# A change to a kernel

A Trainium2 kernel in raw Bass. Each change is traced through the code before it is run; then its result is given, and at the end why.

## The inputs

From the reference program:

~~~python
kernel_name = 'mk_decoder_preln_d2_seqx_r8_0bf1c4'
~~~

The reference program's inputs, by name, type and shape:

~~~text
x: float32 [2, 512, 128]
ctx_1024: float32 [2, 77, 128]
L0_attn_Wq: float32 [128, 128]
L0_attn_Wk: float32 [128, 128]
L0_attn_Wv: float32 [128, 256]
L0_attn_Wg: float32 [128, 256]
L0_attn_gk_w1: float32 [128, 16]
L0_attn_gk_w2: float32 [16, 128]
L0_attn_gk_b: float32 [128]
L0_attn_Wo: float32 [256, 128]
L0_attn_rms_w: float32 [64]
L0_xattn_in_proj_weight: float32 [384, 128]
L0_xattn_in_proj_bias: float32 [384]
L0_xattn_out_w: float32 [128, 128]
L0_xattn_out_b: float32 [128]
L0_ffn_ln1_weight: float32 [128]
L0_ffn_ln1_bias: float32 [128]
L0_ffn_ln2_weight: float32 [128]
L0_ffn_ln2_bias: float32 [128]
L0_ffn_qkv_weight: float32 [192, 128]
L0_ffn_proj_weight: float32 [128, 128]
L0_ffn_router_weight: float32 [8, 128]
L0_ffn_moe_w1: float32 [8, 128, 256]
L0_ffn_moe_w2: float32 [8, 256, 128]
L1_attn_wq: float32 [128, 1024]
L1_attn_wk: float32 [128, 1024]
L1_attn_wv: float32 [128, 1024]
L1_attn_wo: float32 [1024, 128]
L1_attn_rel_bias: float32 [32, 16]
L1_xattn_w_sim: float32 [384]
L1_xattn_b_sim: float32 [1]
L1_xattn_W_qv: float32 [512, 128]
L1_xattn_b_qv: float32 [128]
L1_ffn_W_in: float32 [128, 512]
L1_ffn_b_in: float32 [512]
L1_ffn_W_out: float32 [512, 128]
L1_ffn_b_out: float32 [128]
~~~

## The kernel

This version passes the check below. Parts that the changes do not touch are left out, as marked.

~~~python
from contextlib import ExitStack
import numpy as np
import concourse.bass as bass
from concourse import mybir
F32 = mybir.dt.float32
F16 = mybir.dt.float16
ALU = mybir.AluOpType
ACT = mybir.ActivationFunctionType
AX = mybir.AxisListType
P = 128
NT = 8
NG = 2
TG = 4
TOK = NT * P
S = TG * P
# ... lines 16 to 22 left out
XH, XD, XS = 16, 8, 77
XN = XH * XS
# ... lines 25 to 27 left out
GN = HG * XS
# ... lines 29 to 34 left out
ROWS = NT
BODY = 2 * ROWS
LAG = 6
RING = 4
FIRST_OUT = ROWS + LAG
# ... lines 40 to 42 left out
SIM_BANK = (1, 0)
# ... lines 44 to 52 left out
SPLIT_JOBS = 4
JOB_BANK = 7
FIRST_BANKS = (6, 7, 4, 5, 6, 7)
JOBS_FROM = 1
STRIP = 2 * S - P
NREL = 4 * P
# ... lines 59 to 65 stand in the diff
PRODUCTS = ((0, 0), (0, 1), (1, 0))
def offsets(parts):
    at, out = 0, {}
    for name, width in parts:
        out[name] = at
        at += width
    return out, at
ROW, NROW = offsets([("rms", GV), ("bv", P), ("out_b", P), ("b_qv", P), ("b_out", P), ("b_sim", 1)])
WA, NWA = offsets([("q", P), ("k", P), ("gk1", LR), ("vg", 2 * DV), ("o", 2 * P)])
WB, NWB = offsets([("in", 3 * P), ("out", P), ("ctxT", NG * XS), ("qkv", 192), ("proj", P), ("router", NE), ("qv", 4 * P)])
WC, NWC = offsets([("inT", F1), ("out", F1)])
CS, NCS = offsets([("ident", P), ("bd", DV), ("causal", CH), ("head16", XH), ("before", NE * NE)])
def build(nc, x, cols, rows, wa, gk2, wb, wc, ctx_rows, cst, spread, of_head, onehot, rel_bias, w1, w2, twqkv, two, out):
    bias_dram = nc.dram_tensor("bias_rows", [TH, P, NREL], F32, kind="Internal").ap()
    stack = ExitStack()
    with stack:
        def sb(name, shape, dtype=F32):
            return stack.enter_context(nc.sbuf_tensor(name, shape, dtype))
        def sem(name):
            return stack.enter_context(nc.semaphore(name))
        banks = stack.enter_context(nc.psum_tensor("bank", [P, 8, 512], F32))
        bank = [banks[:, i, :] for i in range(8)]
# ... lines 88 to 94 left out
        ctxr = sb("ctxr", [XS, NG, P])
        cs = sb("cs", [P, NCS])
        spr = sb("spr", [XS, GN])
# ... lines 98 to 101 left out
        ones = sb("ones", [P, P])
# ... lines 103 to 105 left out
        def row(name, n=P, parts=P):
            return rowp[0:parts, ROW[name]:ROW[name] + n]
        X = sb("X", [P, NT, P])
        XB = sb("XB", [P, NT, P])
        Y = sb("Y", [P, NT, P])
        Z = sb("Z", [P, NT, P])
        YT = sb("YT", [P, TOK])
# ... lines 113 to 118 stand in the diff
        KH = sb("KH", [P, NG * XS], F16)
        KX = sb("KX", [P, 2, NG, HG, XS], F16)
        halves = sb("halves", [P, XH // 2])
        inside = sb("inside", [P, HG])
        VX = sb("VX", [XS, NG, P])
# ... lines 124 to 167 left out
        with ExitStack() as held:
            def moe(name, shape, dtype=F32):
                return held.enter_context(nc.sbuf_tensor(name, shape, dtype))
            QT = moe("QT", [P, 2, TOK], F16)
            PX = moe("PX", [P, 2, XH, XS])
# ... lines 173 to 191 left out
            YM = moe("YM", [P, 2, TOK], F16)
            w1p = [moe(f"w1p{u}", [P, 2, FF], F16) for u in range(2)]
            w2p = [moe(f"w2p{u}", [P, 2, FF], F16) for u in range(2)]
            HF = PT[:, :, :, :].rearrange("p u c q -> p (u c) q")[:, 0:4, :]
            HID = [moe(f"HID{u}", [P, 2, 2, TOK], F16) for u in range(2)]
        with ExitStack() as held:
            def t5(name, shape, dtype=F32):
                return held.enter_context(nc.sbuf_tensor(name, shape, dtype))
            YP = t5("YP", [P, 2, TOK], F16)
            WP = [t5(f"WP{u}", [P, 2, 3 * P], F16) for u in range(2)]
            TQ = [t5(f"TQ{u}", [P, 2, TOK], F16) for u in range(2)]
            TK = [t5(f"TK{u}", [P, 2, TOK], F16) for u in range(2)]
# ... lines 204 to 208 left out
            PTO = t5("PTO", [P, 2, S])
            PTE = Z[:, :, :].rearrange("p (h t) c -> p h (t c)", h=2)
            CTX = t5("CTX", [P, PAIRS, TOK])
            RAW = YT[:, :].rearrange("p (r c) -> p r c", c=2 * P)
            WO = XB
# ... lines 214 to 220 stand in the diff
        arec = sb("arec", [P, NT])
        AST = sb("AST", [XS, NG, S])
        HQ = sb("HQ", [P, TOK])
        HP = sb("HP", [P, TOK])
        mrow = sb("mrow", [1, NG])
# ... lines 226 to 230 left out
        W0 = sb("W0", [P, NG, P])
# ... lines 232 to 239 left out
        names = """ld_x ld_cs ld_a ld_b ld_c ld_d bias_dma dve_c act_c qx_ready konst_ready
            ln_var ln_rstd ln_y ln_tp ln_yt x_done
# ... lines 242 to 248 left out
            rh_ready rj_mm rj_ready bs_mm m_ready as_sub as_exp as_ready ast_mm ast_ready hq_mm hq_copied hq_ready mt_mm mrow_ready mb_mm nm_ready eb_ready hb_mm w0_ready f_mm
            wq_ready wqt_mm win_ready ax_ready ax_mm am_one ab_mm sc_x_ready nr_ready yr_ready zs_ready zr_ready zt_mm zt_ready hm_mm ht_ready hq2_ready fo_mm st_out""".split()
        sm = {n: sem(n) for n in names}
        block = stack.enter_context(nc.Block())
        @block.sync
        def _(sp):
# ... lines 255 to 268 left out
            for c, at, chunk, first, n in head_of_pair():
                sp.dma_start(inhead[at:at + n, c, :], of_head[first:first + n, chunk * XH:chunk * XH + HG]).then_inc(sm["ld_d"], 16)
# ... lines 271 to 273 left out
            sp.dma_start(bias_dram, biasr[:, :].rearrange("h (o c) -> h o c", o=1).to_broadcast([TH, P, NREL])).then_inc(sm["bias_dma"], 16)
            sp.wait_ge(sm["bias_dma"], 48)
            sp.wait_ge(sm["x_done"], 2)
# ... lines 277 to 293 left out
            sp.wait_ge(sm["x_done"], 4)
# ... lines 295 to 300 left out
            for k, (first, n) in enumerate(OUT_PIECES):
                sp.wait_ge(sm["x_done"], 11 + k + 1)
                sp.dma_start(outr[:, first:first + n, :], X[:, first:first + n, :]).then_inc(sm["st_out"], 16)
# ... lines 304 to 309 left out
        def _(pool):
            gp = nc.gpsimd
            gp.memset(konst[:, 0:1], EPS).then_inc(sm["konst_ready"], 1)
            gp.memset(konst[:, 1:2], 1.0).then_inc(sm["konst_ready"], 1)
            gp.memset(reset[:, :], 1.0).then_inc(sm["konst_ready"], 1)
            pool.wait_ge(sm["konst_ready"], 3)
            gp.memset(reset[:, :].rearrange("p (c s) -> p c s", s=CH)[:, :, 0:1], 0.0).then_inc(sm["konst_ready"], 1)
# ... lines 317 to 322 stand in the diff
            gp.tensor_tensor(o, o, rmsc[:, :].to_broadcast([P, 2 * P]), ALU.mult).then_inc(sm["go_weight"], 1)
            pool.wait_ge(sm["konst_ready"], KONST)
            pool.wait_ge(sm["qs_ready"], 2)
            for h in range(GH):
                r = slice(GK * h, GK * h + GK)
                pool.wait_ge(sm["qx_ready"], GH + h)
                gp.tensor_copy(QX[r, TG:NT, h, :], QS[r, S:TOK].rearrange("p (t c) -> p t c", c=P)).then_inc(sm["qx_ready"], 1)
            pool.wait_ge(sm["qx_ready"], 2 * GH)
            def expand_keys(part):
                k = KB[:, :].rearrange("p (b o s) -> p b o s", b=NG, o=1).to_broadcast([P, NG, HG, XS])
                m = inside[:, :].rearrange("p (o h e) -> p o h e", o=1, e=1).to_broadcast([P, NG, HG, XS])
                gp.tensor_tensor(KX[:, part, :, :, :], k, m, ALU.mult).then_inc(sm["kx_ready"], 1)
            pool.wait_ge(sm["ld_cs"], 16)
            head = cs[:, CS["head16"]:CS["head16"] + XH]
            gp.tensor_tensor(halves[:, :], head[:, 0:XH // 2], head[:, XH // 2:XH], ALU.add).then_inc(sm["kx_ready"], 1)
            pool.wait_ge(sm["kx_ready"], 1)
            gp.tensor_tensor(inside[:, :], halves[:, 0:HG], halves[:, HG:2 * HG], ALU.add).then_inc(sm["kx_ready"], 1)
# ... lines 340 to 342 left out
            gp.tensor_tensor(KH[:, :], KB[:, :], ones[:, 0:1].to_broadcast([P, NG * XS]), ALU.mult).then_inc(sm["kx_ready"], 1)
            pool.wait_ge(sm["kx_ready"], 4)
            gp.tensor_tensor(KB[:, :], KB[:, :], KH[:, :], ALU.subtract).then_inc(sm["kx_ready"], 1)
# ... lines 346 to 348 left out
            for c, (_, n) in enumerate(PIECES):
                m = inhead[0:n, c, :].rearrange("p (h o) -> p h o", o=1).to_broadcast([n, HG, XD])
                gp.tensor_copy(HB[0:n, c, :].rearrange("p (h d) -> p h d", d=XD), m).then_inc(sm["vb_ready"], 1)
            def quantise_weights():
                pool.wait_ge(sm["ws_ready"], 1)
                w = WQ[:, :].rearrange("p (j d) -> p j d", d=P)
                by = scw[:, :].rearrange("p (j o) -> p j o", o=1).to_broadcast([P, 2 * FB, P])
                gp.tensor_tensor(w, wC[:, :].rearrange("p (j d) -> p j d", d=P), by, ALU.mult).then_inc(sm["wq_ready"], 1)
                pool.wait_ge(sm["wq_ready"], 1)
                gp.tensor_scalar(WQ[:, :], WQ[:, :], MAGIC, None, ALU.add).then_inc(sm["wq_ready"], 1)
                pool.wait_ge(sm["wq_ready"], 2)
                gp.tensor_scalar(WQ[:, :], WQ[:, :], MAGIC, 127.0, ALU.subtract, ALU.min).then_inc(sm["wq_ready"], 1)
                pool.wait_ge(sm["wq_ready"], 3)
                by = inw[:, FB:2 * FB].rearrange("p (j o) -> p j o", o=1).to_broadcast([P, FB, P])
                gp.tensor_tensor(w[:, FB:2 * FB, :], w[:, FB:2 * FB, :], by, ALU.mult).then_inc(sm["wq_ready"], 1)
            for g in range(NG):
                t = slice(TG * g, TG * g + TG)
                pool.wait_ge(sm["x_done"], 2 + g - 1)
                b = row("out_b").rearrange("p (o d) -> p o d", o=1).to_broadcast([P, TG, P])
                gp.tensor_tensor(XB[:, t, :], X[:, t, :], b, ALU.add).then_inc(sm["xb_ready"], 1)
            def split_weights(name, e, u):
                dst, w = {"w1": (w1p[u], w1s[u][:, :]), "w2": (w2p[u], w2s[u][:, :, :].rearrange("p c d -> p (c d)"))}[name]
                pool.wait_ge(sm[f"{name}_ld{u}"], (e - u) * 8 + 16)
                gp.tensor_tensor(dst[:, 0, :], w, ones[:, 0:1].to_broadcast([P, FF]), ALU.mult).then_inc(sm[f"{name}_split"], 1)
                pool.wait_ge(sm[f"{name}_split"], e * 2 + 1)
                gp.tensor_tensor(dst[:, 1, :], w, dst[:, 0, :], ALU.subtract).then_inc(sm[f"{name}_split"], 1)
# ... lines 375 to 378 left out
            for t in range(TG):
# ... lines 380 to 382 left out
                gp.tensor_copy(a, v).then_inc(sm["at_pool"], 1)
            for g in range(NG):
                t = slice(TG * g, TG * g + TG)
                pool.wait_ge(sm["h2_ready"], g + 1)
                gp.tensor_tensor(X[:, t, :], X[:, t, :], H2[:, t, :], ALU.add).then_inc(sm["xh_ready"], 1)
# ... lines 388 to 396 left out
            def strip_part(pair, u, part):
                h, n = part // 3, part % 3
                src = band[:, bass.ds(pair * 2 + h, 1), :].rearrange("p o c -> p (o c)")
                side = (STRIP - BAND) // 2
                if n == 0:
                    ins = gp.tensor_copy(strip[u][:, h, side:side + BAND], src)
                elif n == 1:
                    ins = gp.tensor_copy(strip[u][:, h, 0:side], src[:, 0:1].to_broadcast([P, side]))
                else:
                    ins = gp.tensor_copy(strip[u][:, h, side + BAND:STRIP], src[:, BAND - 1:BAND].to_broadcast([P, side]))
                ins.then_inc(sm["strip_ready"], 1)
            pool.wait_ge(sm["ld_band"], 16)
            for u in range(2):
                for part in range(6):
                    strip_part(u, u, part)
            def split_part(i, u, part):
                w = wqkv[u][:, :, :].rearrange("p n c -> p (n c)")
                if part == 0:
                    pool.wait_ge(sm[f"tw{u}"], (i + 1) * 16)
                    gp.tensor_tensor(WP[u][:, 0, :], w, ones[:, 0:1].to_broadcast([P, 3 * P]), ALU.mult).then_inc(sm["tw_split"], 1)
                else:
                    pool.wait_ge(sm["tw_split"], (i * 2 + u) * 2 + 1)
                    gp.tensor_tensor(WP[u][:, 1, :], w, WP[u][:, 0, :], ALU.subtract).then_inc(sm["tw_split"], 1)
            for u in range(2):
                for part in range(2):
                    split_part(0, u, part)
            pool.sem_inc(sm["ctt_ready"], RING)
            def t5_step(i, n, s, last):
                if on(s, 5, last):
# ... lines 426 to 431 left out
                    gp.tensor_tensor(dst, raw[:, 0:P], raw[:, P:2 * P], ALU.mult).then_inc(sm["ctt_ready"], 1)
                for u in range(2):
                    part = s - (LAG + 2 * u)
                    if part in (0, 1) and not last:
                        if part == 0:
                            pool.wait_ge(sm["pj_mm"], (i * 2 + u + 1) * JOBS)
                        split_part(i + 1, u, part)
                for u in range(2):
                    part = 2 * (s - (ROWS * (u + 1) + 2))
                    if 0 <= part < 6 and not last:
                        if part == 0:
                            pool.wait_ge(sm["ttr_ready"], (i * BODY + ROWS * (u + 1)) * 2)
                        strip_part(i * 2 + 2 + u, u, part)
                        strip_part(i * 2 + 2 + u, u, part + 1)
# ... lines 446 to 452 stand in the diff
                t = slice(TG * g, TG * g + TG)
                pool.wait_ge(sm["x_done"], 9 + 2 * g)
                b = row("b_out").rearrange("p (o d) -> p o d", o=1).to_broadcast([P, TG, P])
                gp.tensor_tensor(XB[:, t, :], X[:, t, :], b, ALU.add).then_inc(sm["xb_ready"], 1)
        @block.scalar
        def _(act):
# ... lines 459 to 465 left out
            def rstd_of(n, g):
                t = slice(TG * g, TG * g + TG)
                act.wait_ge(sm["ln_var"], nth_norm(n, g))
                link(sc.activation(lnv[:, t], mv[:, t, 1], ACT.Ln, bias=eps))
                sc.activation(rstd[:, t], lnv[:, t], ACT.Exp, scale=-0.5).then_inc(sm["ln_rstd"], 1)
            def take_yt(m, g, scale=None, bias=None):
                act.wait_ge(sm["ln_tp"], 2 * m + g + 1)
                dst = YT[:, S * g:S * g + S]
                if scale is None:
                    ins = sc.copy(dst, bank[6 + g][:, :])
                else:
                    ins = sc.activation(dst, bank[6 + g][:, :], ACT.Identity, bias=bias, scale=scale)
                ins.then_inc(sm["ln_yt"], 1)
            act.preload_act_table_set("natural_log_exp_and_others")
            act.wait_ge(sm["konst_ready"], 2)
# ... lines 481 to 487 left out
            for g in range(NG):
# ... lines 489 to 492 left out
                sc.activation(LA[:, c], LA[:, c], ACT.Ln, bias=one).then_inc(sm["l_ready"], 1)
            act.wait_ge(sm["ld_a"], 48)
            act.wait_ge(sm["vx_ready"], 1)
            sc.activation(KB[:, :], bank[7][:, 0:NG * XS], ACT.Identity, bias=col("bk")).then_inc(sm["kb_ready"], 1)
            act.wait_ge(sm["bias_mm"], 1)
            sc.copy(biasr[:, :], bank[6][0:TH, :]).then_inc(sm["bias_ready"], 1)
            act.wait_ge(sm["konst_ready"], KONST)
# ... lines 500 to 536 left out
            def query_high(g):
                act.wait_ge(sm["qt_mm"], g + 1)
                sc.activation(QT[:, 0, S * g:S * g + S], bank[(4, 7)[g]][:, :], ACT.Identity, bias=col("bq")).then_inc(sm["qt_hi"], 1)
# ... lines 540 to 589 left out
            for g in range(NG):
                c = slice(S * g, S * g + S)
                act.wait_ge(sm["ln_yt"], 6 + g + 1)
                sc.copy(YM[:, 0, c], YT[:, c]).then_inc(sm["ym_hi"], 1)
# ... lines 594 to 629 left out
            def rstd_tiles(count, first, n):
                t = slice(first, first + n)
                act.wait_ge(sm["ln_var"], count)
                link(sc.activation(lnv[:, t], mv[:, t, 1], ACT.Ln, bias=eps))
                sc.activation(rstd[:, t], lnv[:, t], ACT.Exp, scale=-0.5).then_inc(sm["ln_rstd"], 1)
            def take_tiles(k, first, n, b):
                act.wait_ge(sm["ln_tp"], 10 + k)
                sc.copy(YT[:, P * first:P * first + P * n], bank[b][:, 0:P * n]).then_inc(sm["ln_yt"], 1)
            def t5_step(i, n, s, last):
                def exponential(h):
# ... lines 640 to 642 left out
                    sc.activation(p, p, ACT.Exp, bias=nmx[:, r % RING, h:h + 1], scale=-1.0,
                                  accum_out=psm[:, r % RING, h:h + 1]).then_inc(sm["exp_ready"], 1)
                if on(s, 3, last):
# ... lines 646 to 650 left out
                if on(s, 1, last):
                    exponential(0)
                job = t5_job(s, last)
                if job:
                    j, u, ahead = job
                    high_part(i * 2 + ahead, j, u)
                if on(s, 1, last):
# ... lines 658 to 664 stand in the diff
                if last and s == FIRST_OUT + 7:
                    rstd_tiles(TAIL + 2, TG, TG - 1)
            t5_steps(act, t5_step)
            def similarity_exp(g):
                act.wait_ge(sm["as_sub"], g + 1)
                a = AS[:, TG * g:TG * g + TG, :]
                sc.activation(a, a, ACT.Exp).then_inc(sm["as_exp"], 1)
            def take_ast(g):
                act.wait_ge(sm["ast_mm"], g + 1)
                sc.copy(AST[:, g, :], bank[AST_BANK[g]][0:XS, :]).then_inc(sm["ast_ready"], 1)
            def maxima_exp(g):
                act.wait_ge(sm["nm_ready"], g + 1)
                sc.activation(eb[:, TG * g:TG * g + TG], M[:, TG * g:TG * g + TG], ACT.Exp, bias=nmb[:, g:g + 1]).then_inc(sm["eb_ready"], 1)
            def take_context(g):
                act.wait_ge(sm["hq_mm"], g + 1)
                sc.copy(HQ[:, S * g:S * g + S], bank[SIM_BANK[g]][:, :]).then_inc(sm["hq_copied"], 1)
# ... lines 681 to 693 left out
            for i in range(TG):
                ins = sc.activation(Y[:, i, :], X[:, i, :], ACT.Identity, bias=nmr[:, i:i + 1], scale=rstd[:, i:i + 1])
# ... lines 696 to 701 left out
            for g in range(NG):
                sc.activation(ZT[:, S * g:S * g + S], bank[SIM_BANK[g]][:, :], ACT.Identity, bias=konst[:, 2:3],
                              scale=scx[:, 0:1]).then_inc(sm["zr_ready"], 1)
            act.wait_ge(sm["sc_x_ready"], 1)
            for g in range(NG):
                for j in range(FB):
                    n = 4 * g + j
                    act.wait_ge(sm["hm_mm"], n + 1)
                    sc.activation(HT[:, j, S * g:S * g + S], bank[HID_BANK[n % 4]][:, :], ACT.Gelu, bias=col(f"bin{j}"),
                                  scale=sgel[:, j:j + 1]).then_inc(sm["ht_ready"], 1)
        @block.tensor
        def _(pe):
# ... lines 714 to 716 left out
            def keep_busy(b, n):
                for _ in range(n):
                    mm(bank[b][:, 2 * P:3 * P], ones[:, :], ones[:, :], start=True, stop=True)
# ... lines 720 to 731 left out
            def wB_(name, n, off=0):
                return wB[:, WB[name] + off:WB[name] + off + n]
# ... lines 734 to 736 left out
            for g in range(NG):
                pe.wait_ge(sm["ln_yt"], g + 1)
                mm(bank[4 + g][0:LR, :], wA_("gk1", LR), YT[:, S * g:S * g + S], start=True, stop=True).then_inc(sm["h1_mm"], 1)
# ... lines 740 to 743 left out
            mm(bank[7][:, 0:NG * XS], wB_("in", P, P), wB_("ctxT", NG * XS), start=True, stop=True).then_inc(sm["kv_x_mm"], 1)
# ... lines 745 to 747 left out
            for g in range(NG):
                c = slice(S * g, S * g + S)
                mm(bank[g][:, :], wA_("q", P), YT[:, c], start=True, stop=True)
                mm(bank[2 + g][:, :], wA_("k", P), YT[:, c], start=True, stop=True).then_inc(sm["qk_mm"], 1)
            pe.wait_ge(sm["bias_dma"], 32)
            mm(bank[6][0:TH, :], relb[:, :], oh[:, :], start=True, stop=True).then_inc(sm["bias_mm"], 1)
            pe.wait_ge(sm["konst_ready"], KONST)
# ... lines 755 to 757 left out
            for t in range(2):
                mm(bank[6 + t][:, :], YT[:, P * t:P * t + P], wA_("vg", 2 * DV), start=True, stop=True).then_inc(sm["vg_mm"], 1)
# ... lines 760 to 804 left out
            def gla_vg(t):
                pe.wait_ge(sm["vg_ready"], t - 1)
                mm(bank[6 + t % 2][:, :], YT[:, P * t:P * t + P], wA_("vg", 2 * DV), start=True, stop=True).then_inc(sm["vg_mm"], 1)
# ... lines 808 to 842 left out
            def queries(g):
                pe.wait_ge(sm["ln_yt"], 2 + g + 1)
                mm(bank[(4, 7)[g]][:, :], wB_("in", P), YT[:, S * g:S * g + S], start=True, stop=True).then_inc(sm["qt_mm"], 1)
# ... lines 846 to 859 left out
            def ctx_o(i):
                pe.wait_ge(sm["ct_ready"], i + 1)
                if i == TG:
                    pe.wait_ge(sm["x_done"], 2 + 1)
                mm(bank[7][:, P * (i % TG):P * (i % TG) + P], CT[:, i % 2, :], wB_("out", P), start=True, stop=True).then_inc(sm["co_mm"], 1)
# ... lines 865 to 881 left out
            for i in range(NT):
# ... lines 883 to 899 left out
                if i == 0:
                    pe.wait_ge(sm["x_done"], 2)
# ... lines 902 to 911 left out
            def qkv(g):
                pe.wait_ge(sm["ln_yt"], 4 + g + 1)
                for i in range(TG * g, TG * g + TG):
# ... lines 915 to 917 left out
                    mm(bank[i % 4][:, a:192], YT[:, P * i:P * i + P], wB_("qkv", 192 - a, a), start=True, stop=True).then_inc(sm["qkv_mm"], 1)
# ... lines 919 to 1006 left out
                    pe.wait_ge(sm["to_ready"], max(tile - 1, 1))
# ... lines 1008 to 1010 left out
            def tiles_t(count, tiles, b):
                pe.wait_ge(sm["ln_y"], count)
                for n, i in enumerate(tiles):
                    ins = tr(bank[b][:, P * n:P * n + P], Y[:, i, :])
                ins.then_inc(sm["ln_tp"], 1)
            def similarity(g, tiles):
                pe.wait_ge(sm["rh_ready"], 1)
                for i in tiles:
                    t = i - TG * g
                    ins = mm(bank[SIM_BANK[g]][:, XS * t:XS * t + XS], YT[:, P * i:P * i + P], RH[:, g, :],
                             start=False, stop=(t == TG - 1), skip_group_check=True)
                if t == TG - 1:
                    ins.then_inc(sm["bs_mm"], 1)
            pe.wait_ge(sm["tw_split"], 2)
            for j in range(SPLIT_JOBS):
                project(j, 0, FIRST_BANKS[j])
# ... lines 1027 to 1037 stand in the diff
                    if s == FIRST_OUT + 3:
                        pe.wait_ge(sm["ttr_ready"], PAIRS * ROWS * 2)
                        mm(bank[3][0:1, 0:NG * XS], col("ws2"), wB_("ctxT", NG * XS), start=True, stop=True).then_inc(sm["rj_mm"], 1)
                    if s == FIRST_OUT + 5:
                        tiles_t(TAIL + 1, range(TG), 2)
                if on(s, 0, last):
# ... lines 1044 to 1060 left out
                job = t5_job(s, last)
# ... lines 1062 to 1072 left out
                if on(s, 2, last):
# ... lines 1074 to 1083 left out
                if on(s, 4, last):
# ... lines 1085 to 1091 left out
                    for h in range(2):
                        mm(bank[6][TD * h:TD * h + TD, P:2 * P], rps[:, r % RING, h:h + 1].to_broadcast([P, TD]), ident, start=True, stop=True)
# ... lines 1094 to 1105 left out
            def maximum_rows(g):
                pe.wait_ge(sm["mrow_ready"], g + 1)
                mm(bank[MAX_BANK[g]][:, P:P + 1], ones[0:1, :], mrow[:, g:g + 1], start=True, stop=True).then_inc(sm["mb_mm"], 1)
            def attention_t(g):
                pe.wait_ge(sm["as_ready"], g + 1)
                for t in range(TG):
                    ins = tr(bank[AST_BANK[g]][0:XS, P * t:P * t + P], AS[:, TG * g + t, :])
                ins.then_inc(sm["ast_mm"], 1)
            def context_out(g):
                pe.wait_ge(sm["ast_ready"], g + 1)
                mm(bank[SIM_BANK[g]][:, :], ctxr[:, g, :], AST[:, g, :], start=True, stop=True).then_inc(sm["hq_mm"], 1)
            def weighted_rows(g):
                pe.wait_ge(sm["eb_ready"], g + 1)
                o = bank[MAX_BANK[g]]
                for t in range(TG * g, TG * g + TG):
                    mm(o[:, 2 * P:2 * P + 1], Y[:, t, :], eb[:, t:t + 1], start=(t % TG == 0), stop=(t % TG == TG - 1))
                mm(o[:, 2 * P + 8:2 * P + 8 + TG], ones[:, :], eb[:, TG * g:TG * g + TG], start=True, stop=True).then_inc(sm["hb_mm"], 1)
# ... lines 1123 to 1187 stand in the diff
                for j in range(FB):
                    n = 4 * g + j
# ... lines 1190 to 1196 stand in the diff
                for i in range(first, first + n):
                    for j in range(FB):
                        c = P * i
                        ins = mm(bank[(6, 6, 6, 6, 5, 5, 3, 3)[i]][:, P * (i % TG):P * (i % TG) + P], HT[:, j, c:c + P], WQ[:, F1 + P * j:F1 + P * j + P],
                                 start=(j == 0), stop=(j == FB - 1))
                if first >= 2:
                    ins.then_inc(sm["fo_mm"], 1)
        @block.vector
        def _(dve):
# ... lines 1206 to 1218 left out
            def norm_rows(n, g, src, dst):
                dve.wait_ge(sm["ln_rstd"], nth_norm(n, g))
                for i in range(TG * g, TG * g + TG):
                    ins = vv.tensor_scalar(dst[:, i, :], src[:, i, :], mv[:, i, 0:1], rstd[:, i:i + 1], ALU.subtract, ALU.mult)
# ... lines 1223 to 1229 left out
            def residual(g, src, b, stage, mult=None):
                t = slice(TG * g, TG * g + TG)
                o = bank[b][:, :].rearrange("p (t c) -> p t c", c=P)
                if mult is None:
                    ins = vv.tensor_tensor(X[:, t, :], o, src[:, t, :], ALU.add)
                else:
                    ins = vv.scalar_tensor_tensor(X[:, t, :], o, mult, src[:, t, :], ALU.mult, ALU.add)
                ins.then_inc(sm["x_done"], 1)
            norm(0, X, Y, lambda g: dve.wait_ge(sm["ld_x"], 32))
            dve.wait_ge(sm["ld_a"], 48)
            for g in range(NG):
                dve.wait_ge(sm["gl_mm"], g + 1)
                vv.tensor_scalar(U[:, S * g:S * g + S], bank[4 + g][:, :], col("gk_b"), None, ALU.add).then_inc(sm["u_ready"], 1)
# ... lines 1243 to 1246 left out
            vv.tensor_tensor(VX[:, :, :], bank[7][0:XS, 2 * P:4 * P].rearrange("p (b d) -> p b d", b=NG), bv, ALU.add).then_inc(sm["vx_ready"], 1)
            dve.wait_ge(sm["konst_ready"], KONST)
            for g in range(NG):
# ... lines 1250 to 1257 left out
                vv.tensor_tensor(GC[:, c].rearrange("p (k s) -> p k s", s=CH), g3, mid.to_broadcast([P, CB, CH]), ALU.subtract).then_inc(sm["g_ready"], 1)
# ... lines 1259 to 1297 left out
            def head_sums(g):
                dve.wait_ge(sm["sq_ready"], TG * g + TG)
                vv.tensor_reduce(SS[:, TG * GH * g:TG * GH * (g + 1)], SQ[:, TG * g:TG * g + TG, :].rearrange("p t (h d) -> p (t h) d", d=GV),
                                 AX.X, ALU.add).then_inc(sm["ss_ready"], 1)
# ... lines 1302 to 1319 left out
            def gla_residual(g):
                dve.wait_ge(sm["go_mm"], g + 1)
                residual(g, X, 6, 0)
                dve.wait_ge(sm["x_done"], g + 1)
# ... lines 1324 to 1365 left out
            def query_low(g):
                dve.wait_ge(sm["qt_hi"], g + 1)
                c = slice(S * g, S * g + S)
                vv.scalar_tensor_tensor(QT[:, 1, c], bank[(4, 7)[g]][:, :], col("bq"), QT[:, 0, c], ALU.add, ALU.subtract).then_inc(sm["qt_ready"], 1)
# ... lines 1370 to 1373 left out
            for i in range(NT):
                if i == NT - 1:
                    dve.wait_ge(sm["x_done"], 3)
# ... lines 1377 to 1397 left out
            dve.wait_ge(sm["x_done"], 4)
# ... lines 1399 to 1429 left out
            vv.tensor_tensor(AT[:, TG:NT, :], AT[:, TG:NT, :], A1[:, :, :], ALU.add).then_inc(sm["at_ready"], 1)
            def expert_input(g):
                t = slice(TG * g, TG * g + TG)
                dve.wait_ge(sm["pr_mm"], g + 1)
                vv.tensor_tensor(H2[:, t, :], bank[g][:, :].rearrange("p (t c) -> p t c", c=P), Y[:, t, :], ALU.add).then_inc(sm["h2_ready"], 1)
                dve.wait_ge(sm["h2_ready"], g + 1)
            norm(4, H2, Z, expert_input)
            for g in range(NG):
                c = slice(S * g, S * g + S)
                dve.wait_ge(sm["ym_hi"], g + 1)
                vv.tensor_tensor(YM[:, 1, c], YT[:, c], YM[:, 0, c], ALU.subtract).then_inc(sm["ym_ready"], 1)
            dve.sem_inc(sm["hid_lo"], 4)
            def hidden_low(e, u):
                for j in range(4):
# ... lines 1444 to 1446 left out
                    vv.tensor_tensor(o[:, 1, :], HF[:, j, :], o[:, 0, :], ALU.subtract).then_inc(sm["hid_lo"], 1)
# ... lines 1448 to 1451 left out
            vv.tensor_tensor(lg[:, :, :], r3, b1(gm[:, :]), ALU.subtract).then_inc(sm["lg_ready"], 1)
# ... lines 1453 to 1486 left out
            dve.sem_inc(sm["x_done"], 1)
# ... lines 1488 to 1490 left out
            dve.sem_inc(sm["x_done"], 1)
            dve.wait_ge(sm["x_done"], 4 + 2)
# ... lines 1493 to 1495 left out
            for g in range(NG):
                c = slice(S * g, S * g + S)
                dve.wait_ge(sm["ym_hi"], NG + g + 1)
                vv.tensor_tensor(YP[:, 1, c], bank[6 + g][:, :], YP[:, 0, c], ALU.subtract).then_inc(sm["ln_yt"], 1)
            def low_part(pair, j, u, b=JOB_BANK):
# ... lines 1501 to 1503 left out
                vv.tensor_tensor(lo, bank[b][:, :], hi, ALU.subtract).then_inc(sm["pj_ready"], 1)
            for j in range(SPLIT_JOBS):
                low_part(0, j, 0, FIRST_BANKS[j])
            def t5_step(i, n, s, last):
# ... lines 1508 to 1510 left out
                if on(s, 1, last):
# ... lines 1512 to 1517 left out
                    vv.tensor_tensor_reduce(out=SN[:, r1 % RING, 0, :], in0=bank[2 * (r1 % 2)][:, :], in1=strip[u1][:, 0, c1:c1 + S], scale=-1.0,
                                            scalar=3.0e38, op0=ALU.add, op1=ALU.min,
                                            accum_out=nmx[:, r1 % RING, 0:1]).then_inc(sm["ttr_ready"], 1)
                if on(s, 3, last):
# ... lines 1522 to 1526 left out
                if on(s, 5, last):
# ... lines 1528 to 1531 left out
                if on(s, 1, last):
                    vv.tensor_tensor_reduce(out=SN[:, r1 % RING, 1, :], in0=bank[2 * (r1 % 2) + 1][:, :], in1=strip[u1][:, 1, c1:c1 + S], scale=-1.0,
                                            scalar=3.0e38, op0=ALU.add, op1=ALU.min,
                                            accum_out=nmx[:, r1 % RING, 1:2]).then_inc(sm["ttr_ready"], 1)
                if on(s, 2, last):
# ... lines 1537 to 1539 left out
                job = t5_job(s, last)
# ... lines 1541 to 1545 left out
                if last and 0 <= tile < NT:
                    dve.wait_ge(sm["wo_mm"], tile + 1)
                    vv.tensor_tensor(X[:, tile, :], bank[out_bank(tile)][:, 0:P], X[:, tile, :], ALU.add).then_inc(sm["to_ready"], 1)
                if last and s == ROWS + 2:
                    dve.wait_ge(sm["ld_b"], 64)
                    dve.wait_ge(sm["pj_mm"], PAIRS * JOBS)
                    for g in range(NG):
                        ins = vv.tensor_scalar(RH[:, g, :], wB[:, WB["ctxT"] + XS * g:WB["ctxT"] + XS * g + XS], col("ws3"), col("ws1"), ALU.mult, ALU.add)
                    ins.then_inc(sm["rh_ready"], 1)
# ... lines 1555 to 1562 stand in the diff
                    similarity_max(0)
                    tile_rows(TAIL + 2, PIECE_3)
            def tile_stats(tiles):
                for i in tiles:
                    ins = vv.bn_stats(stats[:, i, :], X[:, i, :])
                link(ins)
                for i in tiles:
                    ins = vv.bn_aggr(mv[:, i, :], stats[:, i, :])
                ins.then_inc(sm["ln_var"], 1)
            def tile_rows(count, tiles):
                dve.wait_ge(sm["ln_rstd"], count)
                for i in tiles:
                    ins = vv.tensor_scalar(Y[:, i, :], X[:, i, :], mv[:, i, 0:1], rstd[:, i:i + 1], ALU.subtract, ALU.mult)
                ins.then_inc(sm["ln_y"], 1)
            def per_tile(a, n):
                return a.rearrange("p (t o) -> p t o", o=1).to_broadcast([P, n, XS])
            def similarity_max(g):
                dve.wait_ge(sm["bs_mm"], g + 1)
                t = slice(TG * g, TG * g + TG)
                s3 = bank[SIM_BANK[g]][:, 0:TG * XS].rearrange("p (t s) -> p t s", s=XS)
# ... lines 1583 to 1585 left out
                vv.tensor_tensor(AS[:, t, :], s3, per_tile(M[:, t], TG), ALU.subtract).then_inc(sm["as_sub"], 1)
            def similarity_sum(g):
                t = slice(TG * g, TG * g + TG)
                dve.wait_ge(sm["as_exp"], g + 1)
                link(vv.tensor_reduce(asum[:, t], AS[:, t, :], AX.X, ALU.add))
                link(vv.reciprocal(arec[:, t], asum[:, t]))
            def similarity_norm(g):
                t = slice(TG * g, TG * g + TG)
                vv.tensor_tensor(AS[:, t, :], AS[:, t, :], per_tile(arec[:, t], TG), ALU.mult).then_inc(sm["as_ready"], 1)
            def maximum_row(g):
                dve.wait_ge(sm["mt_mm"], g + 1)
                vv.tensor_reduce(mrow[:, g:g + 1], bank[MAX_BANK[g]][0:1, 0:P], AX.X, ALU.max).then_inc(sm["mrow_ready"], 1)
# ... lines 1598 to 1600 left out
            def context_times_norm(g):
                dve.wait_ge(sm["hq_mm"], g + 1)
                dve.wait_ge(sm["hq_copied"], g + 1)
                c = slice(S * g, S * g + S)
                vv.tensor_tensor(HP[:, c], bank[SIM_BANK[g]][:, :], YT[:, c], ALU.mult).then_inc(sm["hq_ready"], 1)
            def weighted_norm(g):
                dve.wait_ge(sm["hb_mm"], g + 1)
                o = bank[MAX_BANK[g]]
                link(vv.tensor_reduce(bs[:, g:g + 1], o[:, 2 * P + 8:2 * P + 8 + TG], AX.X, ALU.add))
                link(vv.reciprocal(bs[:, g:g + 1], bs[:, g:g + 1]))
                link(vv.tensor_tensor(hb[:, g:g + 1], o[:, 2 * P:2 * P + 1], bs[:, g:g + 1], ALU.mult))
                qv = WB["qv"]
                vv.scalar_tensor_tensor(W0[:, g, :], wB[:, qv + 3 * P:qv + 4 * P], hb[:, g:g + 1], wB[:, qv:qv + P], ALU.mult, ALU.add).then_inc(sm["w0_ready"], 1)
            def bi_residual(k, first, n):
                dve.wait_ge(sm["f_mm"], k + 1)
                dve.wait_ge(sm["xb_ready"], 2 + (1 if first < TG else 2))
                t = slice(first, first + n)
                c = P * (first % TG)
                o = bank[FUSED_BANK[first]][:, c:c + P * n].rearrange("p (t c) -> p t c", c=P)
                vv.tensor_tensor(X[:, t, :], o, XB[:, t, :], ALU.add).then_inc(sm["x_done"], 1)
                dve.wait_ge(sm["x_done"], 8 + k + 1)
                tile_stats(range(first, first + n))
            t5_steps(dve, t5_step)
            dve.wait_ge(sm["to_ready"], NT)
            dve.sem_inc(sm["x_done"], 2)
            tile_stats((NT - 1,))
            similarity_sum(0)
            tile_rows(TAIL + 3, (NT - 1,))
            similarity_norm(0)
# ... lines 1630 to 1646 stand in the diff
                vv.tensor_reduce(amxs[:, NG * FB + k:NG * FB + k + 1], Y[:, first:first + n, :].rearrange("p t d -> p (t d)"), AX.X, ALU.max,
                                 apply_absolute_value=True).then_inc(sm["dve_c"], 1)
                count[0] += 1
            dve.wait_ge(sm["yr_ready"], 1)
            piece_max(0, 0, TG)
# ... lines 1652 to 1667 left out
            for g in range(NG):
                z = ZT[:, S * g:S * g + S]
                dve.wait_ge(sm["zr_ready"], g + 1)
                link(vv.tensor_scalar(z, z, MAGIC, 32767.0, ALU.subtract, ALU.min))
# ... lines 1672 to 1680 left out
            for k, (first, n) in enumerate(CHUNKS):
                h = HT[:, :, P * first:P * first + P * n]
                link(vv.tensor_scalar(h, h, scx[:, 1:2], MAGIC, ALU.mult, ALU.add))
                vv.tensor_scalar(h, h, MAGIC, 32767.0, ALU.subtract, ALU.min).then_inc(sm["hq2_ready"], 1)
                if k == 0:
                    vv.tensor_copy(inx[:, 1:2], bank[ALL_BANK][:, 0:1])
            for k, (first, n) in enumerate(OUT_PIECES):
                dve.wait_ge(sm["fo_mm"], k + 1)
                dve.wait_ge(sm["xb_ready"], 4 + (1 if first < TG else 2))
                t = slice(first, first + n)
                c = P * (first % TG)
                o = bank[(6, 5, 3)[k]][:, c:c + P * n].rearrange("p (t c) -> p t c", c=P)
                vv.scalar_tensor_tensor(X[:, t, :], o, inx[:, 1:2], XB[:, t, :], ALU.mult, ALU.add).then_inc(sm["x_done"], 1)
# ... lines 1694 to 1730 left out
    before = np.arange(NE)[None, :] < np.arange(NE)[:, None]
# ... lines 1732 to 1785 left out
~~~

## The check

Each version is built for the chip and then run in the instruction-level simulator with its race detector on. The run must end, and the outputs must be finite and agree with the reference within bounds. A version can fail by a data race, a semaphore race, a deadlock, NaN or inf, wrong values, a read of memory that it has not written, or a refusal by the build. The simulator fills memory that was never written with NaN and refuses most reads of bytes that still belong to an earlier tile. The race detector takes semaphore waits and drains, with what follows from them, as order. Queue order serves between TensorE's matmuls and transposes, except in the row-tile case below; on another engine it does not order a compute instruction's write after an earlier compute instruction's read, whatever the distance. It also counts as data races, when nothing orders them, two engines on one PSUM bank and 32-partition quadrant, reads included; two matmuls from different row tiles of one tiling mode into one bank and quadrant; and two Pool instructions in which different Q7 cores both read or both write the same 16 partitions, the cores being counted from each operand's start partition. A wait on an engine's compute instruction covers its earlier compute instructions. Most reads of SBUF or PSUM bytes last written under another tensor's name are refused, padding included.

## Change 1, to the kernel above

~~~diff
--- before.py
+++ after.py
@@ -59,7 +59,7 @@
 BAND = 3 * P
 F1 = 512
 FB = F1 // P
-KONST = 8
+KONST = 9
 MAGIC = 1.5 * 2.0 ** 23
 COLS = ["gk_b", "bq", "bk", "ln1w", "ln1b", "ln2w", "ln2b", "ws1", "ws2", "ws3", "bin0", "bin1", "bin2", "bin3"]
 COL = {n: i for i, n in enumerate(COLS)}
@@ -113,6 +113,7 @@
         stats = sb("stats", [P, NT, 6])
         mv = sb("mv", [P, NT, 2])
         lnv = sb("lnv", [P, NT])
+        one16 = sb("one16", [1, P], F16)
         nmr = sb("nmr", [P, TG])
         rstd = sb("rstd", [P, NT])
         KB = sb("KB", [P, NG * XS])
@@ -214,7 +215,7 @@
             def probs_t(r, h):
                 return (PTE, PTO)[r % 2][:, h, :]
         RH = sb("RH", [P, NG, XS])
-        rowj = sb("rowj", [1, NG * XS])
+        rowj = sb("rowj", [1, 2, NG * XS], F16)
         M = sb("M", [P, NT])
         AS = sb("AS", [P, NT, XS])
         asum = sb("asum", [P, NT])
@@ -317,6 +318,7 @@
             for tile, value in ((QX, 0.0), (AM, 0.0)):
                 gp.memset(tile[:, :, :, :], value).then_inc(sm["konst_ready"], 1)
             gp.memset(ones[:, :], 1.0).then_inc(sm["konst_ready"], 1)
+            gp.memset(one16[:, :], 1.0).then_inc(sm["konst_ready"], 1)
             gp.memset(konst[:, 2:3], MAGIC).then_inc(sm["konst_ready"], 1)
             pool.wait_ge(sm["ld_b"], 64)
             o = wA[:, WA["o"]:WA["o"] + 2 * P]
@@ -446,7 +448,8 @@
             t5_steps(pool, t5_step)
             for g in range(NG):
                 t = slice(TG * g, TG * g + TG)
-                pool.wait_ge(sm["x_done"], 8 + g - 1)
+                pool.wait_ge(sm["x_done"], 8)
+                pool.wait_ge(sm["as_ready"], NG)
                 b = row("b_qv").rearrange("p (o d) -> p o d", o=1).to_broadcast([P, TG, P])
                 gp.tensor_tensor(XB[:, t, :], X[:, t, :], b, ALU.add).then_inc(sm["xb_ready"], 1)
             for g in range(NG):
@@ -658,7 +661,7 @@
                     exponential(1)
                 if last and s == FIRST_OUT + 4:
                     act.wait_ge(sm["rj_mm"], 1)
-                    sc.activation(rowj[:, :], bank[3][0:1, 0:NG * XS], ACT.Identity, bias=row("b_sim", 1, 1)).then_inc(sm["rj_ready"], 1)
+                    sc.activation(rowj[:, 0, :], bank[3][0:1, 0:NG * XS], ACT.Identity, bias=row("b_sim", 1, 1)).then_inc(sm["rj_ready"], 1)
                     rstd_tiles(TAIL + 1, 0, TG)
                 if last and s == FIRST_OUT + 6:
                     take_tiles(1, 0, TG, 2)
@@ -1027,11 +1030,12 @@
             def t5_step(i, n, s, last):
                 if last and 0 <= s - FIRST_OUT < NT:
                     if s == FIRST_OUT + 7:
-                        pe.wait_ge(sm["rj_ready"], 1)
+                        pe.wait_ge(sm["rj_ready"], 2)
                         pe.wait_ge(sm["to_ready"], 5)
                         for g in range(NG):
-                            rj = rowj[:, XS * g:XS * g + XS].rearrange("p (o s) -> p o s", o=1).to_broadcast([1, TG, XS])
-                            mm(bank[SIM_BANK[g]][:, 0:TG * XS], ones[0:1, :], rj, start=True, stop=False, skip_group_check=True)
+                            for part in range(2):
+                                rj = rowj[:, part, XS * g:XS * g + XS].rearrange("p (o s) -> p o s", o=1).to_broadcast([1, TG, XS])
+                                mm(bank[SIM_BANK[g]][:, 0:TG * XS], one16[:, :], rj, start=(part == 0), stop=False, skip_group_check=True)
                         pe.wait_ge(sm["ln_yt"], 10 + 1)
                         similarity(0, range(TG))
                     out_tile(s - FIRST_OUT)
@@ -1123,65 +1127,68 @@
             def fused(i):
                 b = FUSED_BANK[i]
                 return bank[b][:, P * (i % TG):P * (i % TG) + P], FUSED_BANK.index(b) == i
-            def fused_rows(g):
+            def fused_rows(g, last):
                 pe.wait_ge(sm["w0_ready"], g + 1)
                 for i in range(TG * g, TG * g + TG):
-                    o, first = fused(i)
-                    mm(o, YT[:, P * i:P * i + P], W0[:, g, :], start=first, stop=False, skip_group_check=True)
+                    ins = mm(fused(i)[0], YT[:, P * i:P * i + P], W0[:, g, :], start=False, stop=last, skip_group_check=True)
+                if last:
+                    ins.then_inc(sm["f_mm"], 1)
             def fused_context(g):
                 pe.wait_ge(sm["hq_copied"], g + 1)
                 for i in range(TG * g, TG * g + TG):
-                    mm(fused(i)[0], HQ[:, P * i:P * i + P], wB_("qv", P, P), start=False, stop=False, skip_group_check=True)
-            def fused_product(g, tiles):
+                    o, first = fused(i)
+                    mm(o, HQ[:, P * i:P * i + P], wB_("qv", P, P), start=first, stop=False, skip_group_check=True)
+            def fused_product(g, tiles, last):
                 pe.wait_ge(sm["hq_ready"], g + 1)
                 for i in tiles:
-                    ins = mm(fused(i)[0], HP[:, P * i:P * i + P], wB_("qv", P, 2 * P), start=False, stop=True, skip_group_check=True)
-                ins.then_inc(sm["f_mm"], 1)
+                    ins = mm(fused(i)[0], HP[:, P * i:P * i + P], wB_("qv", P, 2 * P), start=False, stop=last, skip_group_check=True)
+                if last:
+                    ins.then_inc(sm["f_mm"], 1)
             tiles_t(TAIL + 2, PIECE_3, 3)
             pe.wait_ge(sm["to_ready"], NT - 1)
             maxima_t(0)
             pe.wait_ge(sm["ln_yt"], 10 + 2)
             similarity(1, PIECE_3)
+            keep_busy(7, 2)
             tiles_t(TAIL + 3, (NT - 1,), 4)
             attention_t(0)
             pe.wait_ge(sm["ln_yt"], 10 + 3)
             similarity(1, (NT - 1,))
             maximum_rows(0)
-            keep_busy(7, 3)
+            keep_busy(7, 2)
             context_out(0)
+            weighted_rows(0)
             maxima_t(1)
-            weighted_rows(0)
+            attention_t(1)
+            fused_context(0)
             maximum_rows(1)
-            attention_t(1)
-            fused_rows(0)
-            fused_context(0)
-            fused_product(0, range(TG))
+            fused_product(0, range(TG), False)
+            fused_rows(0, True)
             context_out(1)
             weighted_rows(1)
-            fused_rows(1)
             fused_context(1)
-            fused_product(1, (TG, TG + 1))
-            fused_product(1, (TG + 2, TG + 3))
+            fused_rows(1, False)
+            fused_product(1, (TG, TG + 1), True)
+            fused_product(1, (TG + 2, TG + 3), True)
             def all_max(n, b):
                 pe.wait_ge(sm["ax_ready"], n + 1)
                 mm(bank[ROW_BANK][0:1, 0:P], amx[:, n:n + 1], ident, start=True, stop=True).then_inc(sm["ax_mm"], 1)
-                keep_busy(b, 3)
+                keep_busy(b, 1)
                 pe.wait_ge(sm["am_one"], n + 1)
                 mm(bank[ALL_BANK][:, 0:1], ones[0:1, :], am1[:, n:n + 1], start=True, stop=True).then_inc(sm["ab_mm"], 1)
-                keep_busy(b, 7)
-            keep_busy(2, 18)
+                keep_busy(b, (6, 4)[n])
+            keep_busy(2, 8)
             pe.wait_ge(sm["yr_ready"], 1)
             for i in range(TG):
                 ins = tr(bank[SIM_BANK[0]][:, P * i:P * i + P], Y[:, i, :])
             ins.then_inc(sm["zt_mm"], 1)
-            keep_busy(2, 9)
+            keep_busy(2, 3)
             for k in range(2):
                 pe.wait_ge(sm["ln_y"], TAIL + 4 + k)
                 for t in (2 * k, 2 * k + 1):
                     ins = tr(bank[SIM_BANK[1]][:, P * t:P * t + P], Y[:, TG + t, :])
             ins.then_inc(sm["zt_mm"], 1)
             all_max(0, 2)
-            keep_busy(2, 6)
             pe.wait_ge(sm["win_ready"], 1)
             for g in range(NG):
                 pe.wait_ge(sm["zt_ready"], g + 1)
@@ -1190,7 +1197,7 @@
                     if n >= 4:
                         pe.wait_ge(sm["ht_ready"], n - 3)
                     mm(bank[HID_BANK[n % 4]][:, :], WIN[:, P * j:P * j + P], ZT[:, S * g:S * g + S], start=True, stop=True).then_inc(sm["hm_mm"], 1)
-            keep_busy(1, 9)
+            keep_busy(1, 7)
             all_max(1, 1)
             for k, (first, n) in enumerate(CHUNKS):
                 pe.wait_ge(sm["hq2_ready"], k + 1)
@@ -1555,8 +1562,11 @@
                 if last and s == FIRST_OUT + 3:
                     dve.wait_ge(sm["to_ready"], TG)
                     tile_stats(range(TG))
-                if last and s == FIRST_OUT + 5:
+                if last and s == FIRST_OUT + 4:
                     tile_rows(TAIL + 1, range(TG))
+                    dve.wait_ge(sm["rj_ready"], 1)
+                    vv.scalar_tensor_tensor(rowj[:, 1, :], bank[3][0:1, 0:NG * XS], row("b_sim", 1, 1), rowj[:, 0, :], ALU.add,
+                                            ALU.subtract).then_inc(sm["rj_ready"], 1)
                 if last and s == FIRST_OUT + 6:
                     dve.wait_ge(sm["to_ready"], NT - 1)
                     tile_stats(PIECE_3)
@@ -1630,17 +1640,17 @@
             maximum_row(0)
             maximum_negated(0)
             similarity_max(1)
-            maximum_row(1)
             similarity_sum(1)
             similarity_norm(1)
+            maximum_row(1)
             context_times_norm(0)
+            weighted_norm(0)
             maximum_negated(1)
-            weighted_norm(0)
             weighted_norm(1)
+            context_times_norm(1)
             bi_residual(0, 0, TG)
             dve.wait_ge(sm["ln_rstd"], TAIL + 4)
             vv.scalar_tensor_tensor(nmr[:, :], mv[:, 0:TG, 0], -1.0, rstd[:, 0:TG], ALU.mult, ALU.mult).then_inc(sm["nr_ready"], 1)
-            context_times_norm(1)
             for k in range(2):
                 bi_residual(k + 1, TG + 2 * k, 2)
             def piece_max(k, first, n):
~~~

### Trace

1. Diff in order.
- `KONST` goes from 8 to 9.
- New `one16` [1,128] F16. `rowj` becomes [1,2,154] F16.
- Pool gains a memset of `one16`. Its `XB` loop now waits on `x_done` 8 and `as_ready` 2.
- ACT writes `rowj[:, 0, :]`.
- PE waits on `rj_ready` 2 and issues two fp16 products per group into banks 1 and 0.
- The fused product order becomes context first. `start`, `stop` and `f_mm` move with it.
- The PE tail is reordered and the `keep_busy` counts change, with a new `keep_busy(7, 2)`.
- DVE does `tile_rows(TAIL + 1)` one step earlier and adds a low-part op that reads bank 3.
- The DVE tail is reordered.

2. Does `KONST` match the increments? `konst[0]`, `konst[1]` and `reset` give 3, the reset zeros give 4, `QX` and `AM` give 6, `ones` gives 7, `one16` gives 8 and `konst[2]` gives 9. PE executes `pe.wait_ge(sm["konst_ready"], KONST)` early, so `one16` is written and ordered before its first read. The count agrees.

3. Space. `one16` costs 256 bytes per partition. `rowj` had 154*4 = 616 bytes and now has 2*154*2 = 616. Growth is small and the total cannot be formed.

4. `rowj` halves. ACT waits on `rj_mm` 1, reads bank 3, writes part 0 and sets `rj_ready` to 1. DVE has `dve.wait_ge(sm["rj_ready"], 1)`, then computes (bank 3 + b_sim) - part 0 and sets 2. The two increments are ordered, so no wait can be met by different ones. ACT and DVE do not read bank 3 together, because DVE waits for ACT's completed read.
Operands: one PSUM input, one SBUF F16 input, a [1,1] fp32 scalar and an F16 output in SBUF. The scalar is in `rowp`, which DVE already uses through `bv`. All start at partition 0, so no quadrants differ. High plus low keeps about 22 bits, enough for a bias row.

5. Can PE overwrite bank 3 before DVE has read it? The next printed write is `tiles_t(TAIL + 2, PIECE_3, 3)`, after the step with `pe.wait_ge(sm["rj_ready"], 2)`. Between steps +3 and +7 the printed transpose uses bank 2. `out_bank` is left out. If a later output tile used bank 3, ACT's old read could have been ordered by way of DVE's `ln_rstd` wait, formerly at +5; the new DVE read sits at +4, before DVE's later `to_ready` increments. No printed line opens a hole.

6. Does the earlier `tile_rows` block? At s = 18 DVE needs `ln_rstd` TAIL+1. ACT gives it at s = 18 after `rj_mm` (PE, s = 17) and `ln_var` TAIL+1 (DVE, s = 17). DVE's tile 4 add comes first and needs PE's `out_tile(4)`, also at s = 18. ACT's remaining attention work at s = 18 is stage 3, whose DVE counterparts stand above this block. No cycle is visible. Whether `Y` has another name in the left-out lines cannot be told.

7. The matmuls. lhsT is [1,128] F16 and the moving operand is [1,4,77] F16, 308 columns, within one bank. g = 1 starts at 154 bytes, a multiple of 2. `start=(part == 0)` clears once, part 1 accumulates, and `similarity` adds with `start=False`. The sum is right.

8. Pool's `XB`. `x_done` reaches 8 from `dve.sem_inc(sm["x_done"], 2)` after `to_ready` 8, so the `WO` reads are over. `as_ready` 2 comes from `similarity_norm(1)`, which precedes `bi_residual(0)` on DVE. The latter waits on `xb_ready` 3. No cycle, and X is not rewritten before Pool has read it.

9. Accumulation. For g = 0, `fused_context(0)` clears the bank at tile 0 and tiles 1 to 3 overwrite cleared columns. `fused_product(0, ..., False)` adds, and `fused_rows(0, True)` adds and raises `f_mm` to 1. For g = 1, context, rows and two products follow, giving `f_mm` 2 and 3. `bi_residual` waits on 1, 2 and 3. The counts match and all three terms are present.

10. Deadlock over the tail, PE against DVE.
- `weighted_rows(0)` needs `eb_ready` 1, from ACT's `maxima_exp(0)`, which needs `maximum_negated(0)`, which needs `maximum_rows(0)`, already issued.
- `maxima_t(1)` follows `similarity_max(1)`.
- `attention_t(1)` needs `as_ready` 2, which DVE now gives before `maximum_row(1)`.
- `maximum_rows(1)` needs `mrow_ready` 2, and its `mt_mm` 2 is issued.
- `fused_product(0)` needs `hq_ready` 1. `fused_rows(0)` needs `weighted_norm(0)`, whose `hb_mm` 1 is issued.
- `weighted_rows(1)` needs `maximum_negated(1)`, whose `mb_mm` 2 is issued.
- `fused_rows(1)` needs `weighted_norm(1)`; the products need `context_times_norm(1)`, whose `context_out(1)` is issued.
ACT's call order is left out, but an order that worked with the old tail, `take_ast(1)` before `take_context(0)`, still finds its producers earlier. It closes on the printed lines.

11. Bank reuse. `fused_context(0)` now waits only on `hq_copied` 1 where `w0_ready` 1 stood. By then PE also holds `as_ready` 2 and `ast_ready` 1. Not covered are DVE's `maximum_row(1)` and `weighted_norm(0)`, which read `MAX_BANK`, and `context_times_norm(0)`, which reads `SIM_BANK[0]`. Likewise `fused_context(1)` does not cover `weighted_norm(1)`. A conflict needs `FUSED_BANK` to share a bank with `MAX_BANK` or `SIM_BANK[0]`. `FUSED_BANK` and `MAX_BANK` are left out. The first group cannot sit in `MAX_BANK[1]`, since `weighted_rows(1)` would overwrite it. Sharing elsewhere is open, though the banks suffice without it: 0 and 1 for SIM, others for the rest.
The two `MAX_BANK` entries must differ, as the old `weighted_rows(0)` was unordered with `maximum_row(1)`. `AST_BANK[1]` differs from both by similar reasoning, so attention beside `maximum_row(1)` is safe.

12. `keep_busy(7, 2)` now runs before `tiles_t(TAIL + 3)`. Could DVE still be reading output tile 7 in bank 7? PE waited on `to_ready` 7 only, but `tiles_t(TAIL + 2)` waited on `ln_y` TAIL+2, raised at DVE's FIRST_OUT+7 after that step's tile add. The `to_ready` waits of 4 at +3 and 7 at +6 fit tile = s - FIRST_OUT, so tile 7 is covered. Bank 7 is neither `MAX_BANK[0]` nor `AST_BANK[0]`, since the old fill would have raced with their readers.

13. SIM banks. `context_times_norm(1)` reads bank 0 before `bi_residual(0)`, and the later transposes there wait on `ln_y` TAIL+4 or more. Fewer fillers remove no wait.

14. Weighing. Counts, flags, dtypes and the wait graph agree. The riskiest new access is `fused_context(0)` opening its bank without `w0_ready`; unseen bank constants decide it. The DVE read of bank 3 is closed by `pe.wait_ge(sm["rj_ready"], 2)`. The forecast is a pass, with a PSUM bank race as the main remaining risk.

Verdict before the run: it passes the check (chance of passing: 80 in 100).

### Result

The version failed with a data race.

~~~text
PsumBankConflict: PSUM bank conflict (core 0): PE WRITE(bank) and the earlier DVE READ(bank) both use PSUM bank 7, partitions 0-31, and nothing orders them: the earlier instruction is DVE instruction #916 and engine PE is only synchronized with DVE instructions through #915.
Prior Instruction I-5897 : DVE TensorTensor wait:S[wo_mm]>=8 out=[dt.float32@X_set+896:[[1024, 128], [1, 128]]] in=[dt.float32@bank_set+3584:[[4096, 128], [1, 128]], dt.float32@X_set+896:[[1024, 128], [1, 128]]] op=AluOpType.add  update:S[to_ready]++1
Current Instruction I-4338 :  PE Matmult out=[dt.float32@bank_set+3840:[[4096, 128], [1, 128]]] in=[dt.float32@ones_set:[[128, 128], [1, 128]], dt.float32@ones_set:[[128, 128], [1, 128]]] start_tensor_calc=True stop_tensor_calc=True tile_size=(128, 128) tile_position=(0, 0) 
~~~

## Trying a fix

PE's fill matmul writes bank 7 at element 3840 (7 * 512 + 256) while DVE #916, the add of output tile 7 (`wo_mm` >= 8, offset 3584), may still read that bank. Different columns do not help. The new `keep_busy(7, 2)` before `tiles_t(TAIL + 3, ...)` set it off. Step 12 placed `tile_rows(TAIL + 2, PIECE_3)` at FIRST_OUT + 7; by the line numbers it follows `tile_stats(PIECE_3)` inside the FIRST_OUT + 6 block. So `ln_y` TAIL + 2 comes before tile 7's add and, likely, reaches only #915; `to_ready` NT - 1 covers seven adds. PE needs the eighth. Waiting there on `to_ready` NT keeps the fill where the change put it. The other printed fill of bank 7 follows the wait on `ln_y` TAIL + 3, which comes after that add.

~~~diff
--- before.py
+++ after.py
@@ -1150,4 +1150,5 @@
             pe.wait_ge(sm["ln_yt"], 10 + 2)
             similarity(1, PIECE_3)
+            pe.wait_ge(sm["to_ready"], NT)
             keep_busy(7, 2)
             tiles_t(TAIL + 3, (NT - 1,), 4)
~~~

`to_ready` reaches 8 only when tile 7's add is done, so the fill then follows the read of bank 7. The add needs `wo_mm` 8, already issued by PE, and DVE's `similarity_max(0)` before it needs `bs_mm` 1, also issued, so no cycle arises. No count or space changes. What remains is the tail that the run had not reached: `fused_context(0)` opens its bank before `w0_ready`, and `FUSED_BANK` and `MAX_BANK` are left out. A pass is more likely than not. Chance of passing: 66 in 100.

The patched version passed the check.

The run confirms the missing order: with the wait on `to_ready` NT the check passes, though the patched version was not run on a chip. This cures the fault. The two fill matmuls stay at their new place but can no longer start before tile 7's add ends. The transposes behind them already waited for a later DVE step. The lines that set `tile` in DVE's step are left out, so the place of tile 7's add after that `ln_y` increment is inferred from the printed `to_ready` waits; the message, which orders PE only through #915, agrees with it. The pass also shows no conflict at `fused_context(0)`, which the forecast left open.

## Why change 1 failed

The check counts two engines on one PSUM bank and 32-partition quadrant, with nothing to order them, as a race, reads included. Formerly the fill stood behind `tiles_t(TAIL + 3, (NT - 1,), 4)`, whose row DVE computes after `to_ready` NT.

The Trainium skill's PSUM page says that such an overlap raises `PSUM_COLLISION`, even at disjoint columns, and that colliding reads mostly return wrong data. On hardware the run can go wrong if the two coincide.

The trace in hindsight. Step 12 asked the right question and closed it falsely: it said `ln_y` TAIL+2 is "raised at DVE's FIRST_OUT+7 after that step's tile add". The step number was assumed, although the printed kernel fixes it. Its own mapping, tile = s - FIRST_OUT, would then have put tile 7's add after that increment.

Step 13's "Fewer fillers remove no wait" is true but passes over the filler that was added at an earlier place.

Step 11's open worry about `FUSED_BANK` and `MAX_BANK` is no fault under this check: the patched version keeps that order and passes. Step 14 therefore named the wrong access as the riskiest, and its agreement of the wait graph rested on step 12's false cover.

To carry over. When a matmul, a filler included, is added or moved to an earlier place on PE, find the last access, read or write, of another engine to its PSUM bank in the same 32-partition quadrants, whatever the columns, and the exact place at which the semaphore said to cover it is raised.
